# A change to a kernel

A Trainium2 kernel in Tile for eight cores. Each change is traced through the code before it is run; then its result is given, and at the end why.

## The inputs

From the reference program:

~~~python
kernel_name = 'mk_sandwich_d2_jaxref_r4_a6207f'
~~~

The reference program's inputs, by name, type and shape, before any split over the cores:

~~~text
L0_attn_x: bfloat16 [2, 1024, 512]
L0_attn_Wq: bfloat16 [512, 512]
L0_attn_bq: bfloat16 [512]
L0_attn_Wkv: bfloat16 [512, 128]
L0_attn_bkv: bfloat16 [128]
L0_ffn_w1: bfloat16 [1408, 512]
L0_ffn_w2: bfloat16 [1408, 512]
L0_ffn_w3: bfloat16 [512, 1408]
L1_attn_q_w: bfloat16 [512, 512]
L1_attn_kv_w: bfloat16 [256, 512]
L1_attn_c_w: bfloat16 [512, 512]
L1_ffn_w_gate: bfloat16 [512, 2048]
L1_ffn_w_up: bfloat16 [512, 2048]
L1_ffn_w_down: bfloat16 [2048, 512]
~~~

## The kernel

This version passes the check below.

~~~python
import numpy as np
import ml_dtypes
from concourse import mybir
import concourse.bass as bass
BF = mybir.dt.bfloat16
F32 = mybir.dt.float32
I32 = mybir.dt.int32
ACT = mybir.ActivationFunctionType
ALU = mybir.AluOpType
AX = mybir.AxisListType
ALL8 = ("core_a", "core_b", "hbm")
GROUPS = [list(range(8))]
D = 512
NH0 = 1408
HS = NH0 // 8
NI = 2048
EPS = 1e-5
PIECES = ((0, 2), (2, 6), (6, 11))
def input_shard_spec():
    return {
        "L0_ffn_w1": (ALL8, None),
        "L0_ffn_w2": (ALL8, None),
        "L0_ffn_w3": (None, ALL8),
    }
def _tables():
    inv = 1.0 / (10000.0 ** (2.0 * np.arange(16, dtype=np.float32) / 32.0))
    rope = np.zeros((8, 128, 2, 256), np.float32)
    offs = np.zeros((8, 16), np.int32)
    msk = np.zeros((8, 128, 40), np.float32)
    d = np.arange(128) % 32 // 2
    for c in range(8):
        b, j = c // 4, c % 4
        pos = np.concatenate([np.arange(128) + 128 * j, np.arange(128) + 128 * (7 - j)]).astype(np.float32)
        ang = pos[None, :] * inv[d][:, None].astype(np.float32)
        rope[c, :, 0] = np.cos(ang)
        rope[c, :, 1] = np.sin(ang)
        for t in range(3):
            if j > t:
                core, half, qo = 4 * b + t, 0, 0
            else:
                core, half, qo = 4 * b + 3 - t + j, 1, 128
            offs[c, t] = core * 512 + half * 256
            offs[c, 8 + t] = qo
            msk[c, :, t] = 1.0 if j > t else 0.0
            msk[c, :, 4 + t] = 0.0 if j > t else 1.0
        offs[c, 12] = 4 * b
        for a in range(2):
            own = (j, 7 - j)[a]
            for i in range(8):
                kb = (i % 4, 7 - i % 4)[i // 4]
                msk[c, :, 8 + 16 * a + 2 * i] = 1.0 if kb < own else 0.0
                msk[c, :, 9 + 16 * a + 2 * i] = 1.0 if kb == own else 0.0
    ident = np.eye(128, dtype=np.float32)
    tri = (np.arange(128)[:, None] <= np.arange(128)[None, :]).astype(np.float32)
    i = np.arange(32)
    sel = np.broadcast_to((i[None, None, :] % 4 == np.arange(4)[None, :, None]), (128, 4, 32)).reshape(128, 128)
    p = np.arange(128)
    spread = np.stack([(p[:, None] // 32 == p[None, :] // 32) & (p[:, None] % 32 == r) for r in range(4)], 1).reshape(128, 512)
    bf = ml_dtypes.bfloat16
    cst = np.concatenate([ident, tri, sel.astype(np.float32), spread.astype(np.float32), tri.T, (p[:, None] // 32 == np.arange(4)[None, :]).astype(np.float32)], 1)
    return rope.reshape(8, 128, 512).astype(bf), offs, msk, cst.astype(bf)
def kernel(tc, ins, outs):
    nc = tc.nc
    x, out = ins["L0_attn_x"], outs[0]
    rope_np, offs_np, msk_np, cst_np = _tables()
    rope_d = nc.inline_tensor(rope_np, name="ropetab")
    offs_d = nc.inline_tensor(offs_np, name="offstab")
    msk_d = nc.inline_tensor(msk_np, name="msktab")
    cst_d = nc.inline_tensor(cst_np, name="csttab")
    def after(inst, prereq):
        tc.add_manual_dep(inst.ins, prereq.ins.name,
                          mybir.DependencyInfo(mybir.DependencyClass.Sync, mybir.DependencyReason.DATA), reason="order")
    with tc.sbuf_pool(name="sb", bufs=1) as sb, tc.sbuf_pool(name="wk", bufs=2) as wk, \
         tc.psum_pool(name="pbig", bufs=2) as pbig, tc.psum_pool(name="pacc", bufs=2) as pacc:
        turn = [0]
        def acc(shape, dt=F32):
            turn[0] ^= 1
            return pacc.tile(shape, dt, name="acc" if turn[0] else "bcc")
        nc.scalar.preload_act_table_set("natural_log_exp_and_others")
        kvg = sb.tile([128, 8, 512], BF, name="kvg")
        ofull = [sb.tile([128, 8, D], BF, name=f"ofull{t}") for t in range(2)]
        gnorm = sb.tile([1, 8, 1], F32, name="gnorm")
        f0_cm = tc.sbuf_pool(name="f0", bufs=1)
        f0 = f0_cm.__enter__()
        e0_cm = tc.sbuf_pool(name="e0", bufs=1, side="right")
        e0 = e0_cm.__enter__()
        gall = f0.tile([8, 4], F32, name="gall")
        w12g = [f0.tile([128, 8, 8, 16 * (j1 - j0)], BF, name=f"w12g{i}") for i, (j0, j1) in enumerate(PIECES)]
        w3ga = f0.tile([128, 8, D], BF, name="w3ga")
        w3gb = f0.tile([128, 3, D], BF, name="w3gb")
        def bcast(cc, i, dst, src, pat, full, **sizes):
            inc = cc.remote_dma_broadcast_einops(dst, src, remote_sem=cc.sems[i], repeat=pat, sizes=sizes or None)
            cc.wait_inc(cc.sems[i], inc, acquire=[full])
        with tc.collective(replica_groups=GROUPS, shared_outs=[t[:] for t in (gall, *w12g, w3ga, w3gb)], sems=6) as cc:
            w1s = e0.tile([88, 2, D], BF, name="w1s")
            w2s = e0.tile([88, 2, D], BF, name="w2s")
            w3s = e0.tile([128, 4, HS], BF, name="w3s")
            nc.sync.dma_start(out=w1s[:], in_=ins["L0_ffn_w1"].rearrange("(s p) d -> p s d", p=88))
            nc.sync.dma_start(out=w2s[:], in_=ins["L0_ffn_w2"].rearrange("(s p) d -> p s d", p=88))
            nc.sync.dma_start(out=w3s[:], in_=ins["L0_ffn_w3"].rearrange("(o p) h -> p o h", p=128))
            pid = nc.sync.partition_id()
            b_ = pid // 4
            j_ = pid % 4
            xa = sb.tile([128, 2, D], BF, name="xa")
            nc.sync.dma_start(out=xa[:, 0, :], in_=x[bass.ds(b_, 1), bass.ds(j_ * 128, 128), :].rearrange("a p d -> (a p) d"))
            nc.sync.dma_start(out=xa[:, 1, :], in_=x[bass.ds(b_, 1), bass.ds(896 - j_ * 128, 128), :].rearrange("a p d -> (a p) d"))
            cst = sb.tile([128, 1028], BF, name="cst")
            nc.sync.dma_start(out=cst[:], in_=cst_d[:, :])
            ident, tri, sel, spread, low, grp = cst[:, 0:128], cst[:, 128:256], cst[:, 256:384], cst[:, 384:896], cst[:, 896:1024], cst[:, 1024:1028]
            wkv = sb.tile([128, 4, 128], BF, name="wkv")
            nc.sync.dma_start(out=wkv[:], in_=ins["L0_attn_Wkv"].rearrange("(k p) c -> p k c", p=128))
            bkv = sb.tile([1, 128], BF, name="bkv")
            nc.sync.dma_start(out=bkv[:], in_=ins["L0_attn_bkv"][:].unsqueeze(0))
            ones_f = sb.tile([128, 128], F32, name="ones_f")
            nc.vector.memset(ones_f[:], 1.0)
            ones_b = sb.tile([128, 128], BF, name="ones_b")
            nc.vector.memset(ones_b[:], 1.0)
            nhalf = sb.tile([128, 1], F32, name="nhalf")
            nc.vector.memset(nhalf[:], -0.5)
            epst = sb.tile([128, 1], F32, name="epst")
            nc.vector.memset(epst[:], EPS)
            wu_ps = pbig.tile([128, 2, 512], F32, name="big")
            warm = sb.tile([128, 512], BF, name="warm")
            nc.vector.memset(warm[:], 0.0)
            for _ in range(8):
                nc.tensor.matmul(wu_ps[:, 0], lhsT=warm[:, 0:128], rhs=warm[:], start=True, stop=True)
            last = {}
            def switch_tables(name):
                last["table"] = nc.scalar.preload_act_table_set(name)
                after(last["table"], last["act"])
            def ln_coef(src, eps=EPS, on_act=False):
                st = wk.tile([128, 6], F32, name="st", bufs=4)
                mv = wk.tile([128, 2], F32, name="mv", bufs=8)
                ve = wk.tile([128, 1], F32, name="ve", bufs=4)
                rs = wk.tile([128, 1], F32, name="rs", bufs=8)
                nc.vector.bn_stats(st[:], src)
                nc.vector.bn_aggr(mv[:], st[:])
                if on_act:
                    nc.scalar.activation(out=ve[:], in_=mv[:, 1:2], func=ACT.Ln, bias=epst[:], scale=1.0)
                    last["act"] = nc.scalar.activation(out=rs[:], in_=ve[:], func=ACT.Exp, scale=-0.5)
                else:
                    nc.vector.tensor_scalar(out=ve[:], in0=mv[:, 1:2], scalar1=eps, scalar2=None, op0=ALU.add)
                    nc.gpsimd.tensor_tensor(out=rs[:], in0=ve[:], in1=nhalf[:], op=ALU.pow)
                return mv[:, 0:1], rs[:]
            def norm(dst, src, coef):
                nc.vector.tensor_scalar(out=dst, in0=src, scalar1=coef[0], scalar2=coef[1], op0=ALU.subtract, op1=ALU.mult)
            def transpose_to(dst, src, eng="v", nm=None):
                pt = pacc.tile([128, 4, 128], BF, name=nm) if nm else acc([128, 4, 128], BF)
                for k in range(4):
                    nc.tensor.transpose(out=pt[:, k, :], in_=src[:, k * 128:(k + 1) * 128], identity=ident)
                if eng == "v":
                    nc.vector.tensor_copy(dst, pt[:])
                else:
                    nc.scalar.copy(out=dst, in_=pt[:])
            def add_ln(y, xprev, xnew, eps, on_act=True):
                m, rs = ln_coef(y, eps)
                xs = wk.tile([128, D], F32, name="xs")
                nc.vector.scalar_tensor_tensor(out=xs[:], in0=y, scalar=rs, in1=xprev, op0=ALU.mult, op1=ALU.add)
                xn = wk.tile([128, D], BF, name="xn")
                norm(xn[:], xs[:], ln_coef(xs[:]))
                c = wk.tile([128, 1], F32, name="c")
                nc.vector.scalar_tensor_tensor(out=c[:], in0=m, scalar=-1.0, in1=rs, op0=ALU.mult, op1=ALU.mult)
                if on_act:
                    nc.scalar.activation(out=xnew, in_=xs[:], func=ACT.Identity, bias=c[:], scale=1.0)
                else:
                    nc.vector.tensor_scalar(out=xnew, in0=xs[:], scalar1=c[:], scalar2=None, op0=ALU.add)
                return xn
            ps = sb.tile([128, 3], F32, name="ps")
            nc.vector.memset(ps[:], 0.0)
            junk = e0.tile([128, 2, D], BF, name="junk")
            nc.scalar.activation(out=junk[0:88], in_=w1s[:], func=ACT.Abs, accum_out=ps[0:88, 0:1])
            nc.vector.tensor_reduce(out=ps[0:88, 1:2], in_=w2s[:], axis=AX.XY, op=ALU.add, apply_absolute_value=True)
            nc.scalar.activation(out=junk[:].rearrange("p a b -> p (a b)")[:, 0:4 * HS], in_=w3s[:].rearrange("p o h -> p (o h)"), func=ACT.Abs, accum_out=ps[:, 2:3])
            gp = acc([1, 4])
            nc.tensor.matmul(gp[:, 0:3], lhsT=ones_f[:, 0:1], rhs=ps[:], start=True, stop=True)
            gs = sb.tile([1, 4], F32, name="gs")
            nc.scalar.copy(out=gs[:, 0:3], in_=gp[:, 0:3])
            bcast(cc, 0, gall[:, 0:3], gs[:, 0:3], "R p f -> S (R p) f", gall[:])
            scale_sent = cc.last_trigger
            qws = f0.tile([128, 4, D], BF, name="qws")
            after(nc.sync.dma_start(out=qws[:], in_=ins["L1_attn_q_w"].rearrange("(o p) d -> p o d", p=128)), scale_sent)
            kvws = f0.tile([128, 2, D], BF, name="kvws")
            after(nc.sync.dma_start(out=kvws[:], in_=ins["L1_attn_kv_w"].rearrange("(o p) d -> p o d", p=128)), scale_sent)
            msk = sb.tile([128, 40], F32, name="msk")
            after(nc.sync.dma_start(out=msk[:], in_=msk_d[bass.ds(pid, 1), :, :].rearrange("a p f -> (a p) f")), scale_sent)
            rope = sb.tile([128, 2, 256], BF, name="rope")
            after(nc.sync.dma_start(out=rope[:], in_=rope_d[bass.ds(pid, 1), :, :].rearrange("a p (s f) -> (a p) s f", s=2)), scale_sent)
            x1 = sb.tile([128, 2, D], F32, name="x1")
            xn1T = sb.tile([128, 4, 256], BF, name="xn1T")
            wv = wkv[:].rearrange("p k (g two d) -> p k g two d", g=4, two=2)
            bv = bkv[:].rearrange("o (g two d) -> o g two d", g=4, two=2)
            xns = [wk.tile([128, D], BF, name="xn") for t in range(2)]
            for t in range(2):
                norm(xns[t][:], xa[:, t, :], ln_coef(xa[:, t, :], on_act=True))
            w12r = e0.tile([128, 2, 4, HS], BF, name="w12r")
            pw = pbig.tile([128, 2, 512], F32, name="big")
            pwv = pw[:].bitcast(BF)
            for wi, ws in ((0, w1s), (1, w2s)):
                for k in range(4):
                    for s in range(2):
                        nc.tensor.transpose(out=pwv[:, wi, k * HS + s * 88:k * HS + (s + 1) * 88], in_=ws[:, s, k * 128:(k + 1) * 128], identity=ident[0:88, 0:88])
                nc.scalar.copy(out=w12r[:, wi].rearrange("p k h -> p (k h)"), in_=pwv[:, wi, 0:4 * HS])
            thp = pw[:, 0, 500:504]
            nc.tensor.matmul(thp[:, 0:3], lhsT=ones_f[0:8, :], rhs=gall[:, 0:3], start=True, stop=True)
            th = sb.tile([128, 3], F32, name="th")
            nth = sb.tile([128, 3], F32, name="nth")
            n_el = float(NH0 * D)
            nc.vector.tensor_scalar(out=th[:], in0=thp[:, 0:3], scalar1=0.5 / n_el, scalar2=0.5e-8, op0=ALU.mult, op1=ALU.add)
            nc.vector.tensor_scalar(out=nth[:], in0=thp[:, 0:3], scalar1=-0.5 / n_el, scalar2=-0.5e-8, op0=ALU.mult, op1=ALU.add)
            vps = []
            for t in range(2):
                xnT = wk.tile([128, 4, 128], BF, name="xnT")
                transpose_to(xnT[:], xns[t][:])
                vp = acc([128, 64])
                for k in range(4):
                    nc.tensor.matmul(vp[:], lhsT=xnT[:, k, :], rhs=wv[:, k, :, 1, :], start=(k == 0), stop=False)
                nc.tensor.matmul(vp[:], lhsT=ones_b[0:1, :], rhs=bv[:, :, 1, :], start=False, stop=True)
                vps.append(vp)
            w3ra = e0.tile([128, D], BF, name="w3ra")
            w3rb = e0.tile([48, D], BF, name="w3rb")
            pw = pbig.tile([128, 2, 512], F32, name="big")
            pwv = pw[:].bitcast(BF)
            for o in range(4):
                nc.tensor.transpose(out=pwv[:, 0, o * 128:(o + 1) * 128], in_=w3s[:, o, 0:128], identity=ident)
                nc.tensor.transpose(out=pwv[0:48, 1, o * 128:(o + 1) * 128], in_=w3s[:, o, 128:HS], identity=ident)
            nc.scalar.copy(out=w3ra[:], in_=pwv[:, 0, 0:512])
            nc.scalar.copy(out=w3rb[:], in_=pwv[0:48, 1, 0:512])
            def ternary(dst, src, wi, tmp):
                p = src.shape[0]
                nc.vector.tensor_scalar(out=tmp, in0=src, scalar1=nth[0:p, wi:wi + 1], scalar2=None, op0=ALU.is_lt)
                nc.vector.tensor_scalar(out=dst, in0=src, scalar1=th[0:p, wi:wi + 1], scalar2=None, op0=ALU.is_gt)
                nc.vector.tensor_tensor(out=dst, in0=dst, in1=tmp, op=ALU.subtract)
            for i, (j0, j1) in list(enumerate(PIECES))[0:2]:
                n = 16 * (j1 - j0)
                q = e0.tile([128, 2, 4, n], BF, name=f"w12q{i}")
                tmp = e0.tile([128, 2, 4, n], BF, name=f"w12t{i}")
                for wi in range(2):
                    ternary(q[:, wi], w12r[:, wi, :, j0 * 16:j1 * 16], wi, tmp[:, wi])
                bcast(cc, 1 + i, w12g[i][:].rearrange("p r w f -> p r (w f)"), q[:].rearrange("p w k f -> p (w k f)"), "R p f -> S p R f", w12g[i][:])
            filler = acc([128, 512])
            for _ in range(18):
                nc.tensor.matmul(filler[:], lhsT=warm[:, 0:128], rhs=warm[:], start=True, stop=True)
            for t in range(2):
                vn = wk.tile([128, 4, 1, 16], F32, name="vn")
                norm(vn[:].rearrange("p g o d -> p (g o d)"), vps[t][:], ln_coef(vps[t][:], on_act=True))
                nc.vector.tensor_tensor(out=x1[:, t, :].rearrange("p (g h d) -> p g h d", g=4, h=8),
                                        in0=xa[:, t, :].rearrange("p (g h d) -> p g h d", g=4, h=8),
                                        in1=vn[:].to_broadcast([128, 4, 8, 16]), op=ALU.add)
            for t in range(2):
                xn = wk.tile([128, D], BF, name="xn")
                m, rs = ln_coef(x1[:, t, :], on_act=True)
                nb = wk.tile([128, 1], F32, name="nb")
                nc.vector.scalar_tensor_tensor(out=nb[:], in0=m, scalar=-1.0, in1=rs, op0=ALU.mult, op1=ALU.mult)
                last["act"] = nc.scalar.activation(out=xn[:], in_=x1[:, t, :], func=ACT.Identity, bias=nb[:], scale=rs)
                transpose_to(xn1T[:, :, t * 128:(t + 1) * 128], xn[:], "s")
                if t == 0:
                    filler = acc([128, 4, 128])
                    for _ in range(12):
                        nc.tensor.matmul(filler[:], lhsT=warm[:, 0:128], rhs=xn1T[:, :, 0:128], start=True, stop=True)
            for i, (j0, j1) in list(enumerate(PIECES))[2:]:
                n = 16 * (j1 - j0)
                q = e0.tile([128, 2, 4, n], BF, name=f"w12q{i}")
                tmp = e0.tile([128, 2, 4, n], BF, name=f"w12t{i}")
                for wi in range(2):
                    ternary(q[:, wi], w12r[:, wi, :, j0 * 16:j1 * 16], wi, tmp[:, wi])
                bcast(cc, 1 + i, w12g[i][:].rearrange("p r w f -> p r (w f)"), q[:].rearrange("p w k f -> p (w k f)"), "R p f -> S p R f", w12g[i][:])
            w3qa = e0.tile([128, D], BF, name="w3qa")
            w3qb = e0.tile([48, D], BF, name="w3qb")
            w3ta = e0.tile([128, D], BF, name="w3ta")
            w3tb = e0.tile([48, D], BF, name="w3tb")
            ternary(w3qa[:], w3ra[:], 2, w3ta[:])
            ternary(w3qb[:], w3rb[:], 2, w3tb[:])
            bcast(cc, 4, w3ga[:], w3qa[:], "R (j q) o -> S (R q) j o", w3ga[:], j=8, q=16)
            bcast(cc, 5, w3gb[:], w3qb[:], "R (j q) o -> S (R q) j o", w3gb[:], j=3, q=16)
            w3_sent = cc.last_trigger
        with tc.collective(replica_groups=GROUPS, shared_outs=[t[:] for t in (kvg, gnorm, *ofull)], sems=4) as cc:
            qwT = sb.tile([128, 4, D], BF, name="qwT")
            qwR = sb.tile([128, 4, D], BF, name="qwR")
            kvT = sb.tile([128, 4, 256], BF, name="kvT")
            kwR = sb.tile([128, 4, 128], BF, name="kwR")
            cwT = sb.tile([128, 4, D], BF, name="cwT")
            def rotated(dst, src):
                d2 = dst.rearrange("p k (c two) -> p k c two", two=2)
                s2 = src.rearrange("p k (c two) -> p k c two", two=2)
                nc.scalar.mul(out=d2[:, :, :, 0], in_=s2[:, :, :, 1], mul=-1.0)
                nc.scalar.copy(out=d2[:, :, :, 1], in_=s2[:, :, :, 0])
            def prep_kv(k):
                pt = acc([128, 2, 128], BF)
                for o in range(2):
                    nc.tensor.transpose(out=pt[:, o, :], in_=kvws[:, o, k * 128:(k + 1) * 128], identity=ident)
                nc.scalar.copy(out=kvT[:, k, :], in_=pt[:].rearrange("p o c -> p (o c)"))
            def prep_q(k):
                pt = acc([128, 4, 128], BF)
                for o in range(4):
                    nc.tensor.transpose(out=pt[:, o, :], in_=qws[:, o, k * 128:(k + 1) * 128], identity=ident)
                nc.scalar.copy(out=qwT[:, k, :].rearrange("p (r g d) -> p g r d", g=4, r=4), in_=pt[:].rearrange("p g (r d) -> p g r d", r=4))
            prep = [lambda k=k: (prep_kv(k), prep_q(k)) for k in range(4)]
            e0_cm.__exit__(None, None, None)
            f1_cm = tc.sbuf_pool(name="f1", bufs=1, side="right", reuse_waits="tile")
            f1 = f1_cm.__enter__()
            offs = sb.tile([1, 16], I32, name="offs")
            after(nc.sync.dma_start(out=offs[:], in_=offs_d[bass.ds(pid, 1), :]), w3_sent)
            cws = f0.tile([128, 4, D], BF, name="cws")
            after(nc.sync.dma_start(out=cws[:], in_=ins["L1_attn_c_w"].rearrange("(o p) d -> p o d", p=128)), w3_sent)
            wg = f1.tile([128, 4, NI], BF, name="wg")
            wu = f1.tile([128, 4, NI], BF, name="wu")
            wd = f1.tile([128, 4, 4, D], BF, name="wd")
            for k in range(4):
                after(nc.sync.dma_start(out=wg[:, k], in_=ins["L1_ffn_w_gate"][k * 128:(k + 1) * 128, :]), w3_sent)
                after(nc.sync.dma_start(out=wu[:, k], in_=ins["L1_ffn_w_up"][k * 128:(k + 1) * 128, :]), w3_sent)
            switch_tables("exp_and_others")
            hd = f0.tile([128, 11, 256], BF, name="hd")
            jpairs = [(0, 1), (2, 3), (4, 5), (6, 7), (8, 9), (10,)]
            def gather(js):
                i = next(i for i, p in enumerate(PIECES) if p[0] <= js[0] < p[1])
                res = []
                for j in js:
                    jj = j - PIECES[i][0]
                    wj = f0.tile([128, 8, 8, 16], BF, name="wj", bufs=5)
                    nc.vector.tensor_copy(wj[:].rearrange("p w r q -> p r w q"), w12g[i][:, :, :, jj * 16:(jj + 1) * 16])
                    res.append(wj)
                return res
            def hidden(js, wjs):
                pgu = pbig.tile([128, 2, 2, 256], F32, name="big")
                for jn in range(len(js)):
                    for wi in range(2):
                        for k in range(4):
                            nc.tensor.matmul(pgu[:, jn, wi, :], lhsT=wjs[jn][:, wi * 4 + k].rearrange("p r q -> p (r q)"), rhs=xn1T[:, k, :], start=(k == 0), stop=(k == 3))
                return pgu
            with tc.manual_schedule(engines={mybir.EngineType.PE, mybir.EngineType.Activation, mybir.EngineType.DVE}):
                wjs = [gather(jpairs[0]), gather(jpairs[1])]
                pgu = hidden(jpairs[0], wjs.pop(0))
                for n, js in enumerate(jpairs):
                    m = len(js)
                    sg = f0.tile([128, 2, 256], F32, name="sg", bufs=2)
                    after(nc.scalar.activation(out=sg[:, 0:m], in_=pgu[:, 0:m, 0, :], func=ACT.Tanh, scale=0.5), last["table"])
                    if n + 1 < len(jpairs):
                        nxt = hidden(jpairs[n + 1], wjs.pop(0))
                    if prep:
                        prep.pop(0)()
                    if n + 2 < len(jpairs):
                        wjs.append(gather(jpairs[n + 2]))
                    nc.vector.scalar_tensor_tensor(out=hd[:, js[0]:js[0] + m, :], in0=sg[:, 0:m], scalar=1.0, in1=pgu[:, 0:m, 1, :], op0=ALU.add, op1=ALU.mult)
                    pgu = nxt
                o0 = []
                for t in range(2):
                    o = acc([128, D])
                    for j in range(11):
                        w3 = w3ga[:, j, :] if j < 8 else w3gb[:, j - 8, :]
                        nc.tensor.matmul(o[:], lhsT=hd[:, j, t * 128:(t + 1) * 128], rhs=w3, start=(j == 0), stop=(j == 10))
                    o0.append(o)
                idle = acc([128, 512])
                for _ in range(14):
                    nc.tensor.matmul(idle[:], lhsT=warm[:, 0:128], rhs=warm[:], start=True, stop=True)
            rotated(kwR[:], kvT[:, :, 0:128])
            rotated(qwR[:], qwT[:])
            cwp = f0.tile([128, 4, 4, 128], BF, name="cwp")
            for o in range(4):
                nc.scalar.copy(out=cwp[:, o].rearrange("p r (g d) -> p g r d", g=4), in_=cws[:, o, :].rearrange("p (g r d) -> p g r d", g=4, r=4))
            for r in range(4):
                pt = acc([128, 4, 128], BF)
                for o in range(4):
                    nc.tensor.transpose(out=pt[:, o, :], in_=cwp[:, o, r, :], identity=ident)
                nc.scalar.copy(out=cwT[:, r, :], in_=pt[:].rearrange("p o c -> p (o c)"))
            x2 = sb.tile([128, 2, D], F32, name="x2")
            xn2T = sb.tile([128, 4, 256], BF, name="xn2T")
            kvo = sb.tile([128, 512], BF, name="kvo")
            qT = sb.tile([128, 4, 256], BF, name="qT")
            for t in range(2):
                xn = add_ln(o0[t][:], x1[:, t, :], x2[:, t, :], 4 * EPS)
                transpose_to(xn2T[:, :, t * 128:(t + 1) * 128], xn[:], "s")
                tk = slice(t * 128, (t + 1) * 128)
                pk = acc([128, 3, 128])
                for i, w in ((0, kvT), (1, kwR)):
                    for k in range(4):
                        nc.tensor.matmul(pk[:, i, :], lhsT=w[:, k, 0:128], rhs=xn2T[:, k, tk], start=(k == 0), stop=(k == 3))
                for k in range(4):
                    nc.tensor.matmul(pk[:, 2, :], lhsT=xn2T[:, k, tk], rhs=kvT[:, k, 128:256], start=(k == 0), stop=(k == 3))
                kt1 = wk.tile([128, 128], F32, name="kt1")
                kt2 = wk.tile([128, 128], F32, name="kt2")
                nc.vector.tensor_tensor(out=kt1[:], in0=pk[:, 0, :], in1=rope[:, 0, tk], op=ALU.mult)
                nc.vector.tensor_tensor(out=kt2[:], in0=pk[:, 1, :], in1=rope[:, 1, tk], op=ALU.mult)
                nc.vector.tensor_tensor(out=kvo[:, t * 256:t * 256 + 128], in0=kt1[:], in1=kt2[:], op=ALU.add)
                nc.scalar.copy(out=kvo[:, t * 256 + 128:t * 256 + 256], in_=pk[:, 2, :])
            bcast(cc, 0, kvg[:], kvo[:], "R p f -> S p R f", kvg[:])
            kv_sent = cc.last_trigger
            f0_cm.__exit__(None, None, None)
            f2_cm = tc.sbuf_pool(name="f2", bufs=1, reuse_waits="tile")
            f2 = f2_cm.__enter__()
            scale = 1.0 / float(np.sqrt(32.0))
            limit = (60.0 / scale) ** 2
            gk_own = sb.tile([1, 1], F32, name="gkown")
            gq = sb.tile([1, 1], F32, name="gq")
            def exp_scale(q2, k2, name):
                ok = sb.tile([1, 1], F32, name=name + "k")
                nc.vector.tensor_scalar(out=ok[:], in0=q2, scalar1=k2, scalar2=limit, op0=ALU.mult, op1=ALU.is_le)
                ps_ = acc([128, 1])
                nc.tensor.matmul(ps_[:], lhsT=ones_f[0:1, :], rhs=ok[:], start=True, stop=True)
                fs = sb.tile([128, 1], F32, name=name + "s")
                nc.vector.tensor_scalar(out=fs[:], in0=ps_[:], scalar1=scale, scalar2=None, op0=ALU.mult)
                return fs, ps_
            def square_sums(nrm, src, n):
                sq = f2.tile([128, 4, 128], BF, name="sq", bufs=2)
                nc.scalar.activation(out=sq[:, 0:n], in_=src, func=ACT.Square)
                for i in range(n):
                    nc.tensor.matmul(nrm[:, i, :], lhsT=sq[:, i, :], rhs=grp, start=True, stop=True)
            def largest(dst, nrm):
                mx = wk.tile([128, 1], BF, name="nmx")
                nc.vector.tensor_reduce(out=mx[:], in_=nrm, axis=AX.XY, op=ALU.max)
                row = acc([1, 128])
                nc.tensor.matmul(row[:], lhsT=mx[:], rhs=ident, start=True, stop=True)
                nc.vector.tensor_reduce(out=dst, in_=row[:], axis=AX.X, op=ALU.max)
            knrm = acc([128, 2, 4])
            square_sums(knrm[:], kvo[:].rearrange("p (t f) -> p t f", t=2)[:, :, 0:128], 2)
            largest(gk_own[:], knrm[:])
            bcast(cc, 3, gnorm[:], gk_own[:], "R p f -> S p R f", gnorm[:])
            norm_sent = cc.last_trigger
            qnrm = [acc([128, 4, 4]) for _ in range(2)]
            for t in range(2):
                tk = slice(t * 128, (t + 1) * 128)
                pq = pbig.tile([128, 2, 4, 128], F32, name="big")
                for i, w in ((0, qwT), (1, qwR)):
                    for r in range(4):
                        for k in range(4):
                            nc.tensor.matmul(pq[:, i, r, :], lhsT=w[:, k, r * 128:(r + 1) * 128], rhs=xn2T[:, k, tk], start=(k == 0), stop=(k == 3))
                qt1 = wk.tile([128, 4, 128], BF, name="qt1")
                qt2 = wk.tile([128, 4, 128], BF, name="qt2")
                nc.vector.tensor_tensor(out=qt1[:], in0=pq[:, 0], in1=rope[:, 0, tk].unsqueeze(1).to_broadcast([128, 4, 128]), op=ALU.mult)
                nc.vector.tensor_tensor(out=qt2[:], in0=pq[:, 1], in1=rope[:, 1, tk].unsqueeze(1).to_broadcast([128, 4, 128]), op=ALU.mult)
                nc.vector.tensor_tensor(out=qT[:, :, tk], in0=qt1[:], in1=qt2[:], op=ALU.add)
                square_sums(qnrm[t][:], qT[:, :, tk], 4)
            for k in range(4):
                after(nc.sync.dma_start(out=wd[:, k], in_=ins["L1_ffn_w_down"][k * 512:(k + 1) * 512, :].rearrange("(p r) h -> p r h", r=4)), norm_sent)
            gk = sb.tile([1, 1], F32, name="gk")
            nc.vector.tensor_reduce(out=gk[:], in_=gnorm[:].rearrange("p r f -> p (r f)"), axis=AX.X, op=ALU.max)
            gqt = sb.tile([1, 2], F32, name="gqt")
            for t in range(2):
                largest(gqt[:, t:t + 1], qnrm[t][:])
            nc.vector.tensor_tensor(out=gq[:], in0=gqt[:, 0:1], in1=gqt[:, 1:2], op=ALU.max)
            fs_all, ok_ps = exp_scale(gq[:], gk[:], "all")
            okb = sb.tile([128, 1], F32, name="okb")
            nc.vector.tensor_copy(okb[:], ok_ps[:])
            flag = sb.tile([1, 1], I32, name="flag")
            nc.vector.tensor_scalar(out=flag[:], in0=gq[:], scalar1=gk[:], scalar2=limit, op0=ALU.mult, op1=ALU.is_gt)
            vals = {}
            for i, hi_ in [(t, 4096 - 256) for t in range(3)] + [(8 + t, 128) for t in range(3)] + [(12, 4)]:
                vals[i] = nc.gpsimd.value_load(offs[0:1, i:i + 1], min_val=0, max_val=hi_)
            Z, O = [None, None], [None, None]
            slots, n_acc, tot = [], {0: 0, 1: 0}, {}
            qA, qB = qT[:, :, 0:128], qT[:, :, 128:256]
            probs = {}
            def scores(n):
                kb, qb, diag, _ = slots[n]
                P = f2.tile([128, 4, 4, 128], BF, name="P", bufs=4)
                for half in range(2):
                    sp = pbig.tile([128, 2, 4, 128], F32, name="big")
                    for gi in range(2):
                        g = 2 * half + gi
                        nc.tensor.matmul(sp[:, gi], lhsT=kb[32 * g:32 * g + 32, :], rhs=qb[32 * g:32 * g + 32], start=True, stop=True, tile_position=(32 * g, 0))
                    last["act"] = nc.scalar.activation(out=P[:, 2 * half:2 * half + 2], in_=sp[:], func=ACT.Exp, scale=fs_all[:])
                if diag:
                    nc.vector.tensor_tensor(out=P[:].rearrange("p g r q -> p (g r) q"), in0=P[:].rearrange("p g r q -> p (g r) q"),
                                            in1=tri.unsqueeze(1).to_broadcast([128, 16, 128]), op=ALU.mult)
                probs[n] = P
            def weigh(n):
                P = probs.pop(n)
                for a, vblk, sblk in slots[n][3]:
                    st, sp_ = n_acc[a] == 0, n_acc[a] == tot[a] - 1
                    n_acc[a] += 1
                    for g in range(4):
                        nc.tensor.matmul(O[a][32 * g:32 * g + 32], lhsT=vblk[:, 32 * g:32 * g + 32], rhs=P[:, g], start=st, stop=sp_, tile_position=(0, 32 * g))
                    for r in range(4):
                        for g in range(4):
                            nc.tensor.matmul(Z[a][32 * g:32 * g + 32], lhsT=sblk[:, 32 * r:32 * r + 32], rhs=P[:, g, r, :], start=st and r == 0, stop=sp_ and r == 3, tile_position=(0, 32 * g))
            oT = sb.tile([128, 2, 4, 128], BF, name="oT")
            oS = f2.tile([128, 2, 4, 128], BF, name="oS")
            nc.gpsimd.memset(oS[:], 0.0)
            x3 = sb.tile([128, 2, D], F32, name="x3")
            xn3T = sb.tile([128, 2, 4, 128], BF, name="xn3T")
            def finish_attention(a):
                rz = wk.tile([128, 128], BF, name="rz")
                with nc.allow_low_precision(reason="1 / Z is a bf16 matmul operand"):
                    nc.vector.reciprocal(rz[:], Z[a][:])
                rb = pacc.tile([128, 4, 128], F32, name=("acc", "bcc")[a])
                for r in range(4):
                    nc.tensor.matmul(rb[:, r, :], lhsT=spread[:, r * 128:(r + 1) * 128], rhs=rz[:], start=True, stop=True)
                rbs = wk.tile([128, 4, 128], F32, name="rbs")
                nc.scalar.mul(out=rbs[:], in_=rb[:], mul=okb[:])
                nc.vector.tensor_tensor(out=oT[:, a], in0=O[a][:], in1=rbs[:], op=ALU.mult)
                nc.vector.tensor_tensor(out=oT[:, a], in0=oT[:, a], in1=oS[:, a], op=ALU.add)
            def safe_attention():
                kst = f2.tile([128, 4, 256], BF, name="hsA")
                nc.gpsimd.tensor_copy(kst[:], kvg[:, bass.ds(vals[12], 4), 0:256])
                kst2 = f2.tile([128, 4, 256], BF, name="kst")
                nc.gpsimd.tensor_copy(kst2[:], kvg[:, bass.ds(vals[12], 4), 256:512])
                bias = f2.tile([128, 2, 8, 128], BF, name="hsB")
                for a in range(2):
                    for i in range(8):
                        c0 = 8 + 16 * a + 2 * i
                        nc.vector.tensor_scalar(out=bias[:, a, i, :], in0=low, scalar1=msk[:, c0 + 1:c0 + 2], scalar2=msk[:, c0:c0 + 1], op0=ALU.mult, op1=ALU.add)
                nc.vector.tensor_scalar(out=bias[:], in0=bias[:], scalar1=1.0, scalar2=1e30, op0=ALU.subtract, op1=ALU.mult)
                oq = f2.tile([128, 8, 128], BF, name="d", bufs=2)
                bf_, of_ = bias[:].rearrange("p a i k -> p (a i k)"), oq[:].rearrange("p n c -> p (n c)")
                qf_ = qT[:].rearrange("p r t -> p (r t)")
                blocks = [(kst, kst2)[i // 4][:, i % 4] for i in range(8)]
                with tc.For_i(0, 2, 1) as a, tc.For_i(0, 4, 1) as r:
                    at = r * 256 + a * 128
                    qc = f2.tile([128, 128], BF, name="qc")
                    nc.vector.tensor_copy(qc[:], qf_[:, bass.ds(at, 128)])
                    bc = f2.tile([128, 8, 128], BF, name="sgl", bufs=2)
                    nc.vector.tensor_copy(bc[:].rearrange("p i k -> p (i k)"), bf_[:, bass.ds(a * 1024, 1024)])
                    oc = f2.tile([128, 128], BF, name="oc")
                    for g in range(4):
                        gs_ = slice(32 * g, 32 * g + 32)
                        sp = pbig.tile([128, 2, 4, 128], F32, name="big")
                        for i, kk in ((0, kst), (1, kst2)):
                            nc.tensor.matmul(sp[:, i], lhsT=qc[gs_, :], rhs=kk[gs_, :, 0:128], start=True, stop=True, tile_position=(32 * g, 0))
                        sm = [f2.tile([128, 4, 128], F32, name="h", bufs=3) for _ in range(2)]
                        mx = wk.tile([128, 4], F32, name="mx")
                        for i in range(2):
                            nc.vector.tensor_tensor(out=sm[i][:], in0=sp[:, i], in1=bc[:, 4 * i:4 * i + 4, :], op=ALU.add)
                            nc.vector.tensor_reduce(out=mx[:, i:i + 1], in_=sm[i][:], axis=AX.XY, op=ALU.max)
                        nc.vector.tensor_tensor(out=mx[:, 2:3], in0=mx[:, 0:1], in1=mx[:, 1:2], op=ALU.max)
                        nc.vector.tensor_scalar(out=mx[:, 3:4], in0=mx[:, 2:3], scalar1=-scale, scalar2=None, op0=ALU.mult)
                        pr = f2.tile([128, 8, 128], BF, name="ab", bufs=2)
                        zz = wk.tile([128, 4], F32, name="zz")
                        for i in range(2):
                            nc.scalar.activation(out=pr[:, 4 * i:4 * i + 4, :], in_=sm[i][:], func=ACT.Exp, scale=scale, bias=mx[:, 3:4], accum_out=zz[:, i:i + 1])
                        nc.vector.tensor_tensor(out=zz[:, 2:3], in0=zz[:, 0:1], in1=zz[:, 1:2], op=ALU.add)
                        nc.vector.reciprocal(zz[:, 3:4], zz[:, 2:3])
                        pt = pacc.tile([128, 8, 128], BF, name="acc")
                        for i in range(8):
                            nc.tensor.transpose(out=pt[:, i, :], in_=pr[:, i, :], identity=ident)
                        pT = f2.tile([128, 8, 128], BF, name="up", bufs=2)
                        nc.vector.tensor_copy(pT[:], pt[:])
                        po = pacc.tile([128, 32], F32, name="bcc")
                        for i in range(8):
                            nc.tensor.matmul(po[:], lhsT=pT[:, i, :], rhs=blocks[i][:, 128 + 32 * g:160 + 32 * g], start=(i == 0), stop=(i == 7))
                        nc.vector.tensor_scalar(out=oc[:, gs_], in0=po[:], scalar1=zz[:, 3:4], scalar2=None, op0=ALU.mult)
                    nc.vector.tensor_copy(of_[:, bass.ds(at, 128)], oc[:])
                pt = pacc.tile([128, 8, 128], BF, name="acc")
                for n in range(8):
                    nc.tensor.transpose(out=pt[:, n, :], in_=oq[:, n, :], identity=ident)
                nc.vector.tensor_copy(oS[:].rearrange("p a r t -> p r a t"), pt[:].rearrange("p (r a) t -> p r a t", a=2))
            def project(a):
                po = pacc.tile([128, D], F32, name=("acc", "bcc")[a])
                for r in range(4):
                    nc.tensor.matmul(po[:], lhsT=oT[:, a, r, :], rhs=cwT[:, r, :], start=(r == 0), stop=(r == 3))
                xn = add_ln(po[:], x2[:, a, :], x3[:, a, :], EPS, on_act=False)
                transpose_to(xn3T[:, a], xn[:], nm=("acc", "bcc")[a])
            wgv = wg[:].rearrange("p k (b c r) -> p k b r c", b=4, r=4)
            wuv = wu[:].rearrange("p k (b c r) -> p k b r c", b=4, r=4)
            def ffn1_hidden(a, hs, b):
                if b % 2 == 0:
                    big = pbig.tile([128, 2, 4, 128], F32, name="big")
                    pg = [big[:, 0], big[:, 1]]
                else:
                    pg = [pacc.tile([128, 4, 128], F32, name=nm)[:] for nm in ("acc", "bcc")]
                for wi, w in ((0, wgv), (1, wuv)):
                    for r in range(4):
                        for k in range(4):
                            nc.tensor.matmul(pg[wi][:, r, :], lhsT=w[:, k, b, r, :], rhs=xn3T[:, a, k, :], start=(k == 0), stop=(k == 3))
                sg = f2.tile([128, 4, 128], F32, name="sgl", bufs=2)
                nc.scalar.activation(out=sg[:], in_=pg[0], func=ACT.Silu)
                h = f2.tile([128, 4, 128], F32, name="h", bufs=3)
                if b % 2 == 1:
                    nc.vector.tensor_tensor(out=h[:], in0=sg[:], in1=pg[1], op=ALU.mult)
                else:
                    up = f2.tile([128, 4, 128], F32, name="up", bufs=2)
                    nc.scalar.copy(out=up[:], in_=pg[1])
                    nc.gpsimd.tensor_tensor(out=h[:], in0=sg[:], in1=up[:], op=ALU.mult)
                return h
            def ffn1_order(h):
                ab = f2.tile([128, 4, 128], F32, name="ab", bufs=2)
                for r in range(4):
                    nc.scalar.activation(out=ab[:, r, :], in_=h[:, r, :], func=ACT.Abs, scale=1.0 - r * 2.0 ** -22)
                return ab
            def ffn1_select(a, hs, b, h, ab):
                hi = f2.tile([128, 2, 128], F32, name="hi", bufs=2)
                lo = f2.tile([128, 2, 128], F32, name="lo", bufs=2)
                abv = ab[:].rearrange("p (a two) t -> p a two t", two=2)
                nc.vector.tensor_tensor(out=hi[:], in0=abv[:, :, 0, :], in1=abv[:, :, 1, :], op=ALU.max)
                nc.vector.tensor_tensor(out=lo[:], in0=abv[:, :, 0, :], in1=abv[:, :, 1, :], op=ALU.min)
                m1 = f2.tile([128, 128], F32, name="m1", bufs=2)
                m2 = f2.tile([128, 128], F32, name="m2", bufs=2)
                nc.vector.tensor_tensor(out=m1[:], in0=hi[:, 0, :], in1=hi[:, 1, :], op=ALU.min)
                nc.vector.tensor_tensor(out=m2[:], in0=lo[:, 0, :], in1=lo[:, 1, :], op=ALU.max)
                nc.vector.tensor_tensor(out=m1[:], in0=m1[:], in1=m2[:], op=ALU.max)
                d = f2.tile([128, 4, 128], F32, name="d", bufs=2)
                (nc.vector if (a, b) == (1, 3) else nc.gpsimd).tensor_tensor(out=d[:], in0=ab[:], in1=m1[:].unsqueeze(1).to_broadcast([128, 4, 128]), op=ALU.subtract)
                nc.vector.scalar_tensor_tensor(out=hs[:, b], in0=d[:], scalar=0.0, in1=h[:], op0=ALU.is_ge, op1=ALU.mult)
            def ffn1_down(a, hs):
                of = acc([128, D])
                for b in range(4):
                    for r in range(4):
                        nc.tensor.matmul(of[:], lhsT=hs[:, b, r, :], rhs=wd[:, b, r, :], start=(b == 0 and r == 0), stop=(b == 3 and r == 3))
                return of
            def finish_ffn1(a, of):
                m, rs = ln_coef(of[:])
                y = wk.tile([128, D], F32, name="xs")
                nc.vector.tensor_scalar(out=y[:], in0=of[:], scalar1=m, scalar2=rs, op0=ALU.subtract, op1=ALU.mult)
                res = wk.tile([128, D], BF, name="res")
                nc.vector.tensor_tensor(out=res[:], in0=y[:], in1=x3[:, a, :], op=ALU.add)
                bcast(cc, 1 + a, ofull[a][:], res[:], "R p f -> S p R f", ofull[a][:])
                for b in range(2):
                    ob = out[b, :, :].rearrange("(k p) d -> p k d", p=128)
                    if a == 0:
                        nc.sync.dma_start(out=ob[:, 0:4, :], in_=ofull[0][:, 4 * b:4 * b + 4, :])
                    else:
                        for j in range(4):
                            eng = nc.sync if j % 2 else nc.scalar
                            eng.dma_start(out=ob[:, 7 - j, :], in_=ofull[1][:, 4 * b + j, :])
            unsafe = nc.values_load(flag[0:1, 0:1], min_val=0, max_val=1)
            with tc.If(unsafe != 0):
                safe_attention()
            kvf = kvg[:].rearrange("p r f -> p (r f)")
            dyn = []
            for t in range(3):
                va = f2.tile([128, 128], BF, name=f"va{t}")
                vb = f2.tile([128, 128], BF, name=f"vb{t}")
                oa = f2.tile([128, 128], BF, name=f"oa{t}")
                ob = f2.tile([128, 128], BF, name=f"ob{t}")
                qd = f2.tile([128, 4, 128], BF, name=f"qd{t}")
                kd = f2.tile([128, 256], BF, name=f"kd{t}")
                nc.vector.tensor_scalar(out=oa[:], in0=sel, scalar1=msk[:, t:t + 1], scalar2=None, op0=ALU.mult)
                nc.vector.tensor_scalar(out=ob[:], in0=sel, scalar1=msk[:, 4 + t:5 + t], scalar2=None, op0=ALU.mult)
                nc.gpsimd.tensor_copy(qd[:], qT[:, :, bass.ds(vals[8 + t], 128)])
                dyn.append((kd, va, vb, oa, ob, qd))
            for t in range(3):
                kd, va, vb = dyn[t][0:3]
                nc.gpsimd.tensor_copy(kd[:], kvf[:, bass.ds(vals[t], 256)])
                nc.vector.tensor_scalar(out=va[:], in0=kd[:, 128:256], scalar1=msk[:, t:t + 1], scalar2=None, op0=ALU.mult)
                nc.vector.tensor_scalar(out=vb[:], in0=kd[:, 128:256], scalar1=msk[:, 4 + t:5 + t], scalar2=None, op0=ALU.mult)
            kst = f2.tile([128, 4, 256], BF, name="kst")
            nc.gpsimd.tensor_copy(kst[:], kvg[:, bass.ds(vals[12], 4), 0:256])
            slots += [
                (kvo[:, 0:128], qA, True, [(0, kvo[:, 128:256], sel)]),
                (kvo[:, 256:384], qB, True, [(1, kvo[:, 384:512], sel)]),
            ]
            for t in range(3):
                kd, va, vb, oa, ob, qd = dyn[t]
                slots.append((kd[:, 0:128], qd[:], False, [(0, va[:], oa[:]), (1, vb[:], ob[:])]))
            for k in range(4):
                slots.append((kst[:, k, 0:128], qB, False, [(1, kst[:, k, 128:256], sel)]))
            tot.update({a: sum(1 for s in slots for c in s[3] if c[0] == a) for a in (0, 1)})
            scores(0)
            scores(1)
            hsA = f2.tile([128, 4, 4, 128], BF, name="hsA")
            hsB = f2.tile([128, 4, 4, 128], BF, name="hsB")
            for a, nm in ((0, "acc"), (1, "bcc")):
                Z[a] = pacc.tile([128, 128], F32, name=nm)
                O[a] = pacc.tile([128, 4, 128], F32, name=nm)
            for n in range(9):
                if n + 2 < 9:
                    scores(n + 2)
                weigh(n)
                if n == 4:
                    finish_attention(0)
                    project(0)
            finish_attention(1)
            switch_tables("silu_and_others")
            project(1)
            units = [(0, hsA, b) for b in range(4)] + [(1, hsB, b) for b in range(4)]
            if True:
                hh = {}
                for n in range(len(units) + 1):
                    if n < len(units):
                        hh[n] = ffn1_hidden(*units[n])
                    if n > 0:
                        ab = ffn1_order(hh[n - 1])
                        ffn1_select(*units[n - 1], hh.pop(n - 1), ab)
                    if n == 5:
                        ofA = ffn1_down(0, hsA)
                    if n == 7:
                        finish_ffn1(0, ofA)
                finish_ffn1(1, ffn1_down(1, hsB))
            f2_cm.__exit__(None, None, None)
            f1_cm.__exit__(None, None, None)
~~~

## The check

Each version is built for the chip and then run in the instruction-level simulator with its race detector on. The run must end, and the outputs must be finite and agree with the reference within bounds. A version can fail by a data race, a semaphore race, a deadlock, NaN or inf, wrong values, a read of memory that it has not written, or a refusal by the build. The simulator fills memory that was never written with NaN and refuses most reads of bytes that still belong to an earlier tile. Tile gives a tile its slot at its first write; tiles of one tag take their slots in the order in which the code first writes them, while other ready work may be reordered; a deadlock over slots is found when the kernel is built.

## Change 1, to the kernel above

~~~diff
--- before.py
+++ after.py
@@ -294,14 +294,17 @@
                 for o in range(4):
                     nc.tensor.transpose(out=pt[:, o, :], in_=qws[:, o, k * 128:(k + 1) * 128], identity=ident)
                 nc.scalar.copy(out=qwT[:, k, :].rearrange("p (r g d) -> p g r d", g=4, r=4), in_=pt[:].rearrange("p g (r d) -> p g r d", r=4))
+            def prep_c(r):
+                pt = pbig.tile([128, 4, 128], BF, name="big")
+                for o in range(4):
+                    nc.tensor.transpose(out=pt[:, o, :], in_=cwp[:, o, r, :], identity=ident)
+                nc.vector.tensor_copy(cwT[:, r, :], pt[:].rearrange("p o c -> p (o c)"))
             prep = [lambda k=k: (prep_kv(k), prep_q(k)) for k in range(4)]
             e0_cm.__exit__(None, None, None)
             f1_cm = tc.sbuf_pool(name="f1", bufs=1, side="right", reuse_waits="tile")
             f1 = f1_cm.__enter__()
             offs = sb.tile([1, 16], I32, name="offs")
             after(nc.sync.dma_start(out=offs[:], in_=offs_d[bass.ds(pid, 1), :]), w3_sent)
-            cws = f0.tile([128, 4, D], BF, name="cws")
-            after(nc.sync.dma_start(out=cws[:], in_=ins["L1_attn_c_w"].rearrange("(o p) d -> p o d", p=128)), w3_sent)
             wg = f1.tile([128, 4, NI], BF, name="wg")
             wu = f1.tile([128, 4, NI], BF, name="wu")
             wd = f1.tile([128, 4, 4, D], BF, name="wd")
@@ -354,14 +357,6 @@
                     nc.tensor.matmul(idle[:], lhsT=warm[:, 0:128], rhs=warm[:], start=True, stop=True)
             rotated(kwR[:], kvT[:, :, 0:128])
             rotated(qwR[:], qwT[:])
-            cwp = f0.tile([128, 4, 4, 128], BF, name="cwp")
-            for o in range(4):
-                nc.scalar.copy(out=cwp[:, o].rearrange("p r (g d) -> p g r d", g=4), in_=cws[:, o, :].rearrange("p (g r d) -> p g r d", g=4, r=4))
-            for r in range(4):
-                pt = acc([128, 4, 128], BF)
-                for o in range(4):
-                    nc.tensor.transpose(out=pt[:, o, :], in_=cwp[:, o, r, :], identity=ident)
-                nc.scalar.copy(out=cwT[:, r, :], in_=pt[:].rearrange("p o c -> p (o c)"))
             x2 = sb.tile([128, 2, D], F32, name="x2")
             xn2T = sb.tile([128, 4, 256], BF, name="xn2T")
             kvo = sb.tile([128, 512], BF, name="kvo")
@@ -429,6 +424,8 @@
                 nc.vector.tensor_tensor(out=qt2[:], in0=pq[:, 1], in1=rope[:, 1, tk].unsqueeze(1).to_broadcast([128, 4, 128]), op=ALU.mult)
                 nc.vector.tensor_tensor(out=qT[:, :, tk], in0=qt1[:], in1=qt2[:], op=ALU.add)
                 square_sums(qnrm[t][:], qT[:, :, tk], 4)
+            cws = f2.tile([128, 4, D], BF, name="hsA")
+            after(nc.sync.dma_start(out=cws[:], in_=ins["L1_attn_c_w"].rearrange("(o p) d -> p o d", p=128)), norm_sent)
             for k in range(4):
                 after(nc.sync.dma_start(out=wd[:, k], in_=ins["L1_ffn_w_down"][k * 512:(k + 1) * 512, :].rearrange("(p r) h -> p r h", r=4)), norm_sent)
             gk = sb.tile([1, 1], F32, name="gk")
@@ -489,11 +486,11 @@
                 nc.vector.tensor_tensor(out=oT[:, a], in0=O[a][:], in1=rbs[:], op=ALU.mult)
                 nc.vector.tensor_tensor(out=oT[:, a], in0=oT[:, a], in1=oS[:, a], op=ALU.add)
             def safe_attention():
-                kst = f2.tile([128, 4, 256], BF, name="hsA")
+                kst = f2.tile([128, 4, 256], BF, name="P", bufs=4)
                 nc.gpsimd.tensor_copy(kst[:], kvg[:, bass.ds(vals[12], 4), 0:256])
                 kst2 = f2.tile([128, 4, 256], BF, name="kst")
                 nc.gpsimd.tensor_copy(kst2[:], kvg[:, bass.ds(vals[12], 4), 256:512])
-                bias = f2.tile([128, 2, 8, 128], BF, name="hsB")
+                bias = f2.tile([128, 2, 8, 128], BF, name="P", bufs=4)
                 for a in range(2):
                     for i in range(8):
                         c0 = 8 + 16 * a + 2 * i
@@ -613,26 +610,27 @@
             unsafe = nc.values_load(flag[0:1, 0:1], min_val=0, max_val=1)
             with tc.If(unsafe != 0):
                 safe_attention()
-            kvf = kvg[:].rearrange("p r f -> p (r f)")
-            dyn = []
-            for t in range(3):
-                va = f2.tile([128, 128], BF, name=f"va{t}")
-                vb = f2.tile([128, 128], BF, name=f"vb{t}")
-                oa = f2.tile([128, 128], BF, name=f"oa{t}")
-                ob = f2.tile([128, 128], BF, name=f"ob{t}")
-                qd = f2.tile([128, 4, 128], BF, name=f"qd{t}")
-                kd = f2.tile([128, 256], BF, name=f"kd{t}")
-                nc.vector.tensor_scalar(out=oa[:], in0=sel, scalar1=msk[:, t:t + 1], scalar2=None, op0=ALU.mult)
-                nc.vector.tensor_scalar(out=ob[:], in0=sel, scalar1=msk[:, 4 + t:5 + t], scalar2=None, op0=ALU.mult)
-                nc.gpsimd.tensor_copy(qd[:], qT[:, :, bass.ds(vals[8 + t], 128)])
-                dyn.append((kd, va, vb, oa, ob, qd))
-            for t in range(3):
-                kd, va, vb = dyn[t][0:3]
-                nc.gpsimd.tensor_copy(kd[:], kvf[:, bass.ds(vals[t], 256)])
-                nc.vector.tensor_scalar(out=va[:], in0=kd[:, 128:256], scalar1=msk[:, t:t + 1], scalar2=None, op0=ALU.mult)
-                nc.vector.tensor_scalar(out=vb[:], in0=kd[:, 128:256], scalar1=msk[:, 4 + t:5 + t], scalar2=None, op0=ALU.mult)
-            kst = f2.tile([128, 4, 256], BF, name="kst")
-            nc.gpsimd.tensor_copy(kst[:], kvg[:, bass.ds(vals[12], 4), 0:256])
+            with tc.issue_after(norm_sent.ins):
+                kvf = kvg[:].rearrange("p r f -> p (r f)")
+                dyn = []
+                for t in range(3):
+                    va = f2.tile([128, 128], BF, name=f"va{t}")
+                    vb = f2.tile([128, 128], BF, name=f"vb{t}")
+                    oa = f2.tile([128, 128], BF, name=f"oa{t}")
+                    ob = f2.tile([128, 128], BF, name=f"ob{t}")
+                    qd = f2.tile([128, 4, 128], BF, name=f"qd{t}")
+                    kd = f2.tile([128, 256], BF, name=f"kd{t}")
+                    nc.vector.tensor_scalar(out=oa[:], in0=sel, scalar1=msk[:, t:t + 1], scalar2=None, op0=ALU.mult)
+                    nc.vector.tensor_scalar(out=ob[:], in0=sel, scalar1=msk[:, 4 + t:5 + t], scalar2=None, op0=ALU.mult)
+                    nc.gpsimd.tensor_copy(qd[:], qT[:, :, bass.ds(vals[8 + t], 128)])
+                    dyn.append((kd, va, vb, oa, ob, qd))
+                for t in range(3):
+                    kd, va, vb = dyn[t][0:3]
+                    nc.gpsimd.tensor_copy(kd[:], kvf[:, bass.ds(vals[t], 256)])
+                    nc.vector.tensor_scalar(out=va[:], in0=kd[:, 128:256], scalar1=msk[:, t:t + 1], scalar2=None, op0=ALU.mult)
+                    nc.vector.tensor_scalar(out=vb[:], in0=kd[:, 128:256], scalar1=msk[:, 4 + t:5 + t], scalar2=None, op0=ALU.mult)
+                kst = f2.tile([128, 4, 256], BF, name="kst")
+                nc.gpsimd.tensor_copy(kst[:], kvg[:, bass.ds(vals[12], 4), 0:256])
             slots += [
                 (kvo[:, 0:128], qA, True, [(0, kvo[:, 128:256], sel)]),
                 (kvo[:, 256:384], qB, True, [(1, kvo[:, 384:512], sel)]),
@@ -645,21 +643,26 @@
             tot.update({a: sum(1 for s in slots for c in s[3] if c[0] == a) for a in (0, 1)})
             scores(0)
             scores(1)
-            hsA = f2.tile([128, 4, 4, 128], BF, name="hsA")
-            hsB = f2.tile([128, 4, 4, 128], BF, name="hsB")
             for a, nm in ((0, "acc"), (1, "bcc")):
                 Z[a] = pacc.tile([128, 128], F32, name=nm)
                 O[a] = pacc.tile([128, 4, 128], F32, name=nm)
+            cwp = f2.tile([128, 4, 4, 128], BF, name="hsB")
+            for o in range(4):
+                nc.vector.tensor_copy(cwp[:, o].rearrange("p r (g d) -> p g r d", g=4), cws[:, o, :].rearrange("p (g r d) -> p g r d", g=4, r=4))
             for n in range(9):
                 if n + 2 < 9:
                     scores(n + 2)
                 weigh(n)
+                if n < 4:
+                    prep_c(n)
                 if n == 4:
                     finish_attention(0)
                     project(0)
             finish_attention(1)
             switch_tables("silu_and_others")
             project(1)
+            hsA = f2.tile([128, 4, 4, 128], BF, name="hsA")
+            hsB = f2.tile([128, 4, 4, 128], BF, name="hsB")
             units = [(0, hsA, b) for b in range(4)] + [(1, hsB, b) for b in range(4)]
             if True:
                 hh = {}
~~~

### Trace

1. The diff, hunk by hunk.
   - `prep_c(r)` is added: a `pbig` tile of tag "big", four transposes of `cwp`, and a VectorE copy into `cwT[:, r, :]`.
   - The `f0` tile `cws` and its DMA, which followed `w3_sent`, go.
   - The `f0` tile `cwp`, its four ScalarE copies and the four `acc` transposes into `cwT` go.
   - `cws` returns in `f2` under tag "hsA", its DMA after `norm_sent`.
   - In `safe_attention`, `kst` and `bias` move from "hsA" and "hsB" to "P" with `bufs=4`.
   - The `dyn` block and `kst` copy go inside `tc.issue_after(norm_sent.ins)`.
   - `cwp` returns under "hsB", filled by VectorE after `scores(1)`; `prep_c(n)` runs for n < 4; `hsA` and `hsB` are created after `project(1)`.

2. `prep_c` names `cwp` before it exists. It is a closure over the kernel's scope and is first called in the loop at n=0, after `cwp = f2.tile(...)`. The name `ident` is bound earlier. This closes.

3. Operands of `prep_c`. The input `cwp[:, o, r, :]` is [128,128] bf16 in SBUF, and the output `pt[:, o, :]` is 128 bf16 in PSUM. The tile is 4*128*2 = 1024 bytes, inside one 2 KiB bank of a two-bank "big" slot. The Trainium skill's PSUM page says a 2-byte transpose lands correctly with unit step and even runs on 4-byte starts; offsets 0, 256, 512 and 768 bytes meet that. VectorE may read PSUM at any dtype and writes bf16 to SBUF. The output `cwT[:, r, :]` is [128,512], and the view "p o c -> p (o c)" matches. Legal.

4. Does removing `acc` calls shift the acc/bcc alternation? `acc` flips `turn` per call; the removed loop called it four times, an even number, so every later call keeps its name. The pool loses pressure there: at that point `o0` still holds one slot of each tag. No new wait over slots.

5. Could `prep_c` have needed `pacc` at its new place? `Z[a]` and `O[a]` take acc, acc, bcc, bcc, which fills both tags. `prep_c` uses "big" instead, whose two slots go around.
   - n=0: `scores(2)` first writes two big tiles, each freed by its Exp; `prep_c(0)` takes the next, freed by the VectorE copy.
   - n=3: `scores(5)` two, then `prep_c(3)`.
   - n=4: `scores(6)` only. n=8: neither.

   The Exp needs `fs_all` and a free P slot; P slots free after `weigh` and, for the diagonal slots, the mask on VectorE. None of these needs a `prep_c` result. `prep_c` needs `cwp`, which needs `cws`. No cycle.

6. Who writes `cwT` before it is read? `project(0)` runs at n=4 and reads `cwT[:, 0..3, :]`; `prep_c(0)` to `prep_c(3)` are traced at n=0 to 3, each writing one r. All four rows precede the read and Tile orders the true dependency. `project(1)` is later still.

7. `cws` in `f2`. The line stands after `f2_cm.__enter__()` and after `norm_sent = cc.last_trigger`, so both names exist. Its size is 4*512*2 = 4096 bytes, equal to hsA's 4*4*128*2 = 4096. The slot lies over memory of the closed `f0`; may the DMA land while `w3ga` or `hd` is still being read? The pool opens with `reuse_waits="tile"`. Tile records the DMA as the tile's first write, so the release waits attach to it. Remote data in `w12g`, `w3ga` and `w3gb` is all acquired by `wait_inc` before the readers whose releases are waited for.

8. Order of `cws` on the sync queue. The DMA waits for `norm_sent`, whose inputs are `gk_own` from `kvo`; nothing there needs `cws`. Behind it come the `wd` loads, which already waited on the same trigger. The removed DMA's only waiter was the cwp copy; the new copy reads the new tile, so its wait is generated afresh. The load's bytes and layout are unchanged.

9. Tag "hsA" with one slot: `cws` first, then `hsA`. `hsA` is first written by `ffn1_select` after `project(1)`; `cws` is released after the four copies into `cwp`, which precede `prep_c`. Tag "hsB": `cwp`, then `hsB`, released after `prep_c(3)`. Were the conditional block still using "hsA", its first write would wait on `cws`, whose readers are traced after the block. The rename to "P" takes that cycle away.

10. Tag "P", four slots. `kst` is 4*256*2 = 2048 bytes, `bias` 2*8*128*2 = 4096, and P 4*4*128*2 = 4096, so the slot size stays. First writes go `kst`, `bias` inside the `If`, then P0 and P1 in the other two slots; P2 waits for the release of `kst`, which ends with the `If`. Nothing in the `If` needs a later P. `kst2` keeps tag "kst", followed by the later `kst`, as the names had it.

11. The VectorE copies into `cwp`. Destination `cwp[:, o]` as p g r d and source `cws[:, o, :]` as p g r d are both [128,4,4,32], one partition dim and three free dims; the `wj` gather on VectorE already carries three free dims after the partition. Data is bf16 on both sides, so values equal the ScalarE copies.

12. `issue_after(norm_sent.ins)`: `after` reads `prereq.ins.name`, so `.ins` is the instruction object that the helper takes. The edges run from later instructions on the trigger's engine to an earlier trigger; the trigger depends on nothing in the block, so no cycle forms. The edge carries no sync, but data waits inside the block are made separately.

13. Activation tables: the removed ScalarE copies did not set `last["act"]`, and the remaining Exp in `scores` still sets it before the silu switch. The ScalarE mul in `finish_attention` is untouched.

14. Space: `f0` loses 8 KiB, `f2` gains no tag and no larger slot. PSUM pools keep their sizes.

15. The riskiest access is the `cws` DMA into reused `f0` bytes, held by `reuse_waits="tile"`; next is the sharing of "hsA" and "hsB", closed by the reads of `cws` and `cwp` all preceding `project(1)`. The forecast is that the version passes, with some doubt left for the scheduler's handling of the slot queues.

Verdict before the run: it passes the check (chance of passing: 83 in 100).

### Result

The version passed the check.

## Why change 1 passed

A near version deadlocked:

~~~text
concourse.bass_interp.DeadlockException: Deadlock detected!
Tile hsA_971 (needed by I-970, BassTileConditionalBlock from kernel.py::611) is waiting for a slot of tag 'hsA' (without tag= or offset=, a tile's tag is its name) of pool 'f2' (bufs=1); all of that tag's slots are held by hsA_858.
If the tiles on a line above must be live at the same time, raise bufs= for their tag or give some of them another tag.
Core 0, ins I-1227, InstTensorCopy from kernel.py::633 deadlocked waiting for instruction I-974, InstTensorCopy from kernel.py::492 to start in instruction I-1227
[cut]
~~~

From that version to this one:

~~~diff
--- before.py
+++ after.py
@@ -487,9 +487,9 @@
                 nc.vector.tensor_tensor(out=oT[:, a], in0=oT[:, a], in1=oS[:, a], op=ALU.add)
             def safe_attention():
-                kst = f2.tile([128, 4, 256], BF, name="hsA")
+                kst = f2.tile([128, 4, 256], BF, name="P", bufs=4)
                 nc.gpsimd.tensor_copy(kst[:], kvg[:, bass.ds(vals[12], 4), 0:256])
                 kst2 = f2.tile([128, 4, 256], BF, name="kst")
                 nc.gpsimd.tensor_copy(kst2[:], kvg[:, bass.ds(vals[12], 4), 256:512])
-                bias = f2.tile([128, 2, 8, 128], BF, name="hsB")
+                bias = f2.tile([128, 2, 8, 128], BF, name="P", bufs=4)
                 for a in range(2):
                     for i in range(8):
~~~

The change could most easily have broken at the slot of tag "hsA". `cws = f2.tile([128, 4, D], BF, name="hsA")` is now written before the `If`, and its last readers, the four `nc.vector.tensor_copy(cwp[:, o]...` lines, are traced after the `If`. A tile inside `safe_attention` under that tag would wait for a release that comes only behind the block if those copies cannot be moved ahead of it.

The near version had this. `kst` was `name="hsA"`, and its message says hsA_971, needed by the conditional block I-970, waits for a slot held by hsA_858; that is `cws`, the only tile of the tag that the code creates before the block. `bias` was `name="hsB"` there, so `cwp` under the same tag had to be written after it, and the copies that release `cws` could not be moved ahead of the block. The message also shows I-1227 waiting for I-974. Counted from the hunk headers, line 492 (I-974) is the `kst2` copy inside the block and line 633 (I-1227) the later `kst` copy of the same tag "kst", so this is downstream of the blocked `If`.

The passing version gives `kst` and `bias` `name="P", bufs=4`, so neither needs the slot of `cws` or `cwp`. The block takes two of four P slots before `scores(0)` and none waits on a later P.

The rule comes from the message and the slot statement under "The check": a tag with `bufs=1` serves its tiles in the order of their first writes. The remaining tiles keep it: `hsA` and `hsB` are first written after `project(1)`, after every read of `cws` and `cwp`.

The trace in hindsight. No step that the verdict rests on is false. Step 4 leaves one thing out: one `acc` call, for a transpose tile, stands between the two `pk` tiles, so both `pk` tiles fall on one tag and the transposes on the other; its conclusion stands.

Steps 9 and 10 decided it: step 9 names the cycle that "hsA" inside the block made in the near version, and step 10 counts `kst`, `bias`, P0 and P1 into the four slots, at 4096 bytes each at most. The run settles that this slot order does not deadlock, and that `prep_c` on "big" finds its slots.

Step 7 rests partly on a guess: what `reuse_waits="tile"` does is not printed. The run shows no race there in the simulator, which settles nothing about the chip.

To carry over. When a tile is given the tag of a `bufs=1` slot that a conditional block also uses, check that all readers of the earlier tile are traced before the block, or can be moved ahead of it.
